# A change to a kernel

A Trainium2 kernel in Tile for eight cores. Each change is traced through the code before it is run; then its result is given, and at the end why.

## The inputs

From the reference program:

~~~python
kernel_name = 'mk_decoder_postln_d1_seqx_r8_7f6edc'
~~~

The reference program's inputs, by name, type and shape, before any split over the cores:

~~~text
x: bfloat16 [8, 256, 128]
ctx_1024: bfloat16 [8, 512, 128]
L0_attn_W_DKV: bfloat16 [128, 32]
L0_attn_W_UK: bfloat16 [32, 128]
L0_attn_W_UV: bfloat16 [32, 128]
L0_attn_W_UQ: bfloat16 [128, 128]
L0_attn_W_O: bfloat16 [128, 128]
L0_xattn_w_q: bfloat16 [128, 128]
L0_xattn_w_k: bfloat16 [128, 128]
L0_xattn_w_v: bfloat16 [128, 128]
L0_xattn_w_o: bfloat16 [128, 128]
L0_ffn_Wg: bfloat16 [128, 8]
L0_ffn_W1: bfloat16 [8, 128, 256]
L0_ffn_W2: bfloat16 [8, 256, 128]
~~~

## The kernel

This version passes the check below.

~~~python
import concourse.bass as bass
import concourse.tile as tile
from concourse import mybir
F32 = mybir.dt.float32
BF = mybir.dt.bfloat16
F16 = mybir.dt.float16
FR = mybir.dt.float32r
ACT = mybir.ActivationFunctionType
OP = mybir.AluOpType
EN = mybir.EngineType
AX = mybir.AxisListType
NH, HD, D, T, TK = 16, 8, 128, 256, 512
NE, HID = 8, 256
SCALE = HD ** -0.5
def input_shard_spec():
    return {
        "x": (("core_a", "core_b", "hbm"), None, None),
        "ctx_1024": (("core_a", "core_b", "hbm"), None, None),
    }
def kernel(tc, ins, outs):
    nc = tc.nc
    x, ctx = ins["x"], ins["ctx_1024"]
    out = outs[0]
    with (
        tc.sbuf_pool(name="const", bufs=1) as cp,
        tc.sbuf_pool(name="work", bufs=2) as wp,
        tc.sbuf_pool(name="pbuf", bufs=4) as pp,
        tc.psum_pool(name="ps_s", bufs=2) as ps_s,
        tc.psum_pool(name="ps_v", bufs=1) as ps_v,
        tc.psum_pool(name="ps_m", bufs=3) as ps_m,
    ):
        def misc(dt=F32):
            return ps_m.tile([128, 512], dt, name="m")
        x3 = cp.tile([128, 2, D], BF, name="x3")
        with tc.manual_schedule(engines={EN.PE, EN.Activation, EN.DVE, EN.Pool}):
            body(tc, nc, ins, x, ctx, x3, cp, wp, pp, ps_s, ps_v, misc)
        every = cp.tile([128, 8, 2, D], BF, name="every")
        with tc.collective(replica_groups=[list(range(8))], shared_outs=[every[:]], sems=1) as cc:
            (recv,) = cc.sems
            n = cc.remote_dma_broadcast_einops(every[:].rearrange("p r t d -> p r (t d)"),
                                               x3[:].rearrange("p t d -> p (t d)"), remote_sem=recv,
                                               repeat="R p f -> S p R f")
            cc.wait_inc(recv, n, acquire=[every[:]])
        nc.sync.dma_start(out=out[:, :, :].rearrange("r (t p) d -> p r t d", p=128), in_=every[:])
def body(tc, nc, ins, x, ctx, x3, cp, wp, pp, ps_s, ps_v, misc):
    def load(q, name, src, shape):
        t = cp.tile(shape, BF, name=name)
        q.dma_start(out=t[:], in_=src)
        return t
    xs = load(nc.sync, "xs", x[0].rearrange("(t p) d -> p t d", p=128), [128, 2, D])
    wdkv = load(nc.scalar, "wdkv", ins["L0_attn_W_DKV"][:, :], [128, 32])
    wuq = load(nc.scalar, "wuq", ins["L0_attn_W_UQ"][:, :], [128, 128])
    uks = ins["L0_attn_W_UK"][:, :].unsqueeze(0).broadcast_to([2, 32, 128])
    wuk = load(nc.sync, "wuk", uks, [64, 128])
    uvs = ins["L0_attn_W_UV"][:, :].unsqueeze(0).broadcast_to([2, 32, 128])
    wuv = load(nc.sync, "wuv", uvs, [64, 128])
    cs = load(nc.sync, "cs", ctx[0].rearrange("(t p) d -> p t d", p=128), [128, 4, D])
    raw = {}
    for nm in ("w_k", "w_v"):
        raw[nm] = load(nc.sync, "raw_" + nm, ins["L0_xattn_" + nm][:, :], [128, 128])
    wo1 = load(nc.sync, "wo1", ins["L0_attn_W_O"][:, :], [128, 128])
    for nm in ("w_q", "w_o"):
        raw[nm] = load(nc.sync, "raw_" + nm, ins["L0_xattn_" + nm][:, :], [128, 128])
    wg = load(nc.sync, "wg", ins["L0_ffn_Wg"][:, :], [128, NE])
    w1 = load(nc.sync, "w1", ins["L0_ffn_W1"].rearrange("e d h -> d e h"), [128, NE, HID])
    w2 = load(nc.sync, "w2", ins["L0_ffn_W2"].rearrange("e (c p) d -> p e c d", p=128), [128, NE, 2, D])
    ones = cp.tile([128, 512], BF, name="ones")
    nc.vector.memset(ones[:], 1.0)
    dummy = cp.tile([128, 1], F32, name="dummy")
    nc.scalar.activation(dummy[:], ones[:, 0:1], ACT.Exp)
    ident = cp.tile([128, 128], BF, name="ident")
    nc.gpsimd.affine_select(out=ident[:], in_=ones[:, 0:128], pattern=[[-1, 128]], base=0,
                            channel_multiplier=1, compare_op=OP.is_equal, fill=0.0)
    warm = ps_v.tile([128, NH, 10], F32, name="pv")
    warmf = warm[:].rearrange("p h d -> p (h d)")
    for i in range(14):
        nc.tensor.matmul(warmf[:, 0:160], lhsT=ones[:, 0:128], rhs=ones[:, 0:160], start=True, stop=True)
    maskn = cp.tile([128, 4, 128], BF, name="maskn")
    nc.vector.memset(maskn[:], 0.0)
    nc.gpsimd.affine_select(out=maskn[:], in_=maskn[:], pattern=[[0, 4], [1, 128]], base=0,
                            channel_multiplier=-1, compare_op=OP.is_ge, fill=-1e30)
    nhalf = cp.tile([128, 1], F32, name="nhalf")
    nc.vector.memset(nhalf[:], -0.5)
    mc = cp.tile([64, 1], F32, name="mc")
    nc.vector.memset(mc[0:32], 0.0)
    nc.vector.memset(mc[32:64], -1.0)
    qb1 = [cp.tile([128, 4, 4, 128], F16, name=f"qb1_{t}") for t in range(2)]
    nc.vector.memset(qb1[0][:], 0.0)
    va1 = cp.tile([128, 2, NH, 10], FR, name="va1")
    nc.vector.tensor_copy(va1[:].rearrange("p t h d -> p (t h) d")[:, :, 8:10],
                          ones[:, 0:1].unsqueeze(2).broadcast_to([128, 2 * NH, 2]))
    mq = cp.tile([128, 1], F32, name="mq")
    mk = cp.tile([128, 1], F32, name="mk")
    idv = ident[:].rearrange("p (g a b d) -> p g a b d", g=4, a=2, b=2)
    nc.vector.tensor_reduce(mq[:], idv[:, :, :, 1], axis=AX.XYZ, op=OP.add, negate=True)
    nc.vector.tensor_reduce(mk[:], idv[:, :, 1].rearrange("p g b d -> p g (b d)"), axis=AX.XY, op=OP.add, negate=True)
    wd2 = cp.tile([128, 2, 32], BF, name="wd2")
    nc.vector.tensor_copy(wd2[:], wdkv[:].unsqueeze(1).broadcast_to([128, 2, 32]))
    xT = cp.tile([128, T], BF, name="xT")
    pt = misc(BF)
    for t in range(2):
        nc.tensor.transpose(pt[:, t * 128:(t + 1) * 128], xs[:, t, :], ident[:])
    nc.vector.tensor_copy(xT[:], pt[:, 0:T])
    def quad(eng, w, name):
        n = w.shape[0]
        wx = cp.tile([n, 512], BF, name=name)
        eng.tensor_copy(wx[:].rearrange("p (h r d) -> p h r d", h=16, r=4),
                        w[:].rearrange("p (h d) -> p h d", d=8).unsqueeze(2).broadcast_to([n, 16, 4, 8]))
        return wx
    wuqx = quad(nc.vector, wuq, "wuqx")
    wukx = quad(nc.gpsimd, wuk, "wukx")
    def split(ps, dst, m, name):
        hi = wp.tile(list(ps.shape), F16, name="hi" + name)
        nc.scalar.copy(hi[:], ps)
        nc.vector.scalar_tensor_tensor(dst, hi[:], m, ps, op0=OP.mult, op1=OP.add)
    pc = misc()
    nc.tensor.matmul(pc[0:64, 0:T], lhsT=wd2[:].rearrange("p r c -> p (r c)"), rhs=xT[:], start=True, stop=True)
    ch = cp.tile([64, T], F16, name="ch")
    q1 = cp.tile([128, 2, 512], F16, name="q1")
    k1 = cp.tile([128, 2, 512], F16, name="k1")
    def proj(dst, w, src):
        for s in range(4):
            nc.tensor.matmul(dst[:, s * 128:(s + 1) * 128], lhsT=w[:, s * 128:(s + 1) * 128], rhs=src, start=True, stop=True)
    def blockdiag(dst, src, engs):
        for g in range(4):
            engs[g].tensor_copy(dst[32 * g:32 * g + 32, :, g, :],
                                src[32 * g:32 * g + 32, :].rearrange("p (s q) -> p s q", s=4))
    pq0 = misc()
    proj(pq0, wuqx, xT[:, 0:128])
    split(pc[0:64, 0:T], ch[:], mc[:], "c")
    split(pq0[:], q1[:, 0], mq[:], "q0")
    pk0 = misc()
    proj(pk0, wukx, ch[:, 0:128])
    pqk = ps_s.tile([128, 2, 512], F32, name="s")
    proj(pqk[:, 0], wukx, ch[:, 128:256])
    proj(pqk[:, 1], wuqx, xT[:, 128:256])
    v, p = nc.vector, nc.gpsimd
    blockdiag(qb1[0], q1[:, 0], [v, v, v, v])
    split(pk0[:], k1[:, 0], mk[:], "k0")
    pv_ = misc()
    for t in range(2):
        nc.tensor.matmul(pv_[:, t * 128:(t + 1) * 128], lhsT=ch[:, t * 128:(t + 1) * 128], rhs=wuv[:],
                         start=True, stop=True)
    def self_unit(t, kt, half):
        def S():
            ps = ps_s.tile([128, 2, 512], F32, name="s")
            pe_mask = t == 0
            if pe_mask:
                for b in range(2):
                    nc.tensor.matmul(ps[:, b], lhsT=ident[:], rhs=maskn[:].rearrange("p s q -> p (s q)"),
                                     start=True, stop=False, skip_group_check=True)
            for b in range(2):
                s = half * 2 + b
                nc.tensor.matmul(ps[:, b], lhsT=k1[:, kt, s * 128:(s + 1) * 128],
                                 rhs=qb1[t][:, s].rearrange("p g q -> p (g q)"),
                                 start=not pe_mask, stop=True, skip_group_check=True)
            return ps
        return dict(S=S, dt=FR, va=va1, kt=kt, h0=8 * half, mask=(t == kt and t == 1))
    k2 = cp.tile([128, TK], F16, name="k2")
    va2 = cp.tile([128, 4, NH, 9], F16, name="va2")
    qb2 = [cp.tile([128, NH, 128], F16, name=f"qb2_{t}") for t in range(2)]
    def cross_unit(t, kt, half):
        def S():
            ps = ps_s.tile([128, 2, 512], F32, name="s")
            for b in range(2):
                h = half * 8 + b * 4
                nc.tensor.matmul(ps[:, b], lhsT=k2[:, kt * 128:(kt + 1) * 128],
                                 rhs=qb2[t][:, h:h + 4].rearrange("p h q -> p (h q)"), start=True, stop=True)
            return ps
        return dict(S=S, dt=BF, va=va2, kt=kt, h0=8 * half, mask=False)
    class Attn:
        def __init__(self, units, nv):
            self.units, self.nv, self.pv, self.ns, self.np, self.ne = units, nv, None, 0, 0, 0
            self.ps, self.pt = {}, {}
        def S(self):
            self.ps[self.ns] = self.units[self.ns]["S"]()
            self.ns += 1
        def E(self):
            i = self.ne
            self.ne += 1
            u = self.units[i]
            pt = pp.tile([128, 8, 128], u["dt"], name="pt")
            ps = self.ps.pop(i)
            nc.scalar.activation(pt[:].rearrange("p h q -> p (h q)"), ps[:].rearrange("p b f -> p (b f)"),
                                 ACT.Exp, scale=SCALE)
            if u["mask"]:
                nc.gpsimd.affine_select(out=pt[:], in_=pt[:], pattern=[[0, 8], [1, 128]], base=0,
                                        channel_multiplier=-1, compare_op=OP.is_ge, fill=0.0)
            self.pt[i] = pt
        def PV(self):
            i = self.np
            self.np += 1
            u = self.units[i]
            if i == 0:
                self.pv = ps_v.tile([128, NH, self.nv], F32, name="pv")
            pt = self.pt.pop(i)
            for j in range(8):
                nc.tensor.matmul(self.pv[:, u["h0"] + j], lhsT=pt[:, j], rhs=u["va"][:, u["kt"], u["h0"] + j],
                                 start=i == 0 and j == 0, stop=i == len(self.units) - 1, skip_group_check=True)
    def layer_norm(y, dst):
        st = wp.tile([128, 6], F32, name="st")
        nc.vector.bn_stats(st[:], y)
        mv = wp.tile([128, 2], F32, name="mv")
        nc.vector.bn_aggr(mv[:], st[:])
        ve = wp.tile([128, 1], F32, name="ve")
        nc.vector.tensor_scalar(ve[:], mv[:, 1:2], 1e-5, None, op0=OP.add)
        rs = wp.tile([128, 1], F32, name="rs")
        nc.gpsimd.tensor_tensor(rs[:], ve[:], nhalf[:], op=OP.pow)
        nc.vector.tensor_scalar(dst, y, mv[:, 0:1], rs[:], op0=OP.subtract, op1=OP.mult)
    identr = cp.tile([128, 128], FR, name="identr")
    identf = cp.tile([128, 128], F32, name="identf")
    identh = cp.tile([128, 128], F16, name="identh")
    wo1r = cp.tile([128, 128], FR, name="wo1r")
    woT = cp.tile([128, 128], FR, name="woT")
    wgf = cp.tile([128, NE], F32, name="wgf")
    wq4 = cp.tile([128, 4, 128], F16, name="wq4")
    x1f = cp.tile([128, 2, D], F32, name="x1f")
    x2f = cp.tile([128, 2, D], F32, name="x2f")
    def attn_out(at, wo, res, idn, dst):
        pv = at.pv
        rc = wp.tile([128, NH], F32, name="rc")
        nc.vector.reciprocal(rc[:], pv[:, :, 8])
        ct = wp.tile([128, NH, 8], FR, name="ct")
        nc.vector.tensor_tensor(ct[:], pv[:, :, 0:8], rc[:].unsqueeze(2).broadcast_to([128, NH, 8]), op=OP.mult)
        py = misc()
        nc.tensor.matmul(py[:, 0:128], lhsT=idn, rhs=res, start=True, stop=False)
        yield
        pt = misc(FR)
        nc.tensor.transpose(pt[:, 0:128], ct[:].rearrange("p h d -> p (h d)"), identr[:])
        ctT = wp.tile([128, 128], FR, name="ctT")
        nc.vector.tensor_copy(ctT[:], pt[:, 0:128])
        yield
        nc.tensor.matmul(py[:, 0:128], lhsT=ctT[:], rhs=wo, start=False, stop=True)
        layer_norm(py[:, 0:128], dst)
        yield
    def cross_q(t):
        pt = misc()
        nc.tensor.transpose(pt[:, 0:128], x1f[:, t], identf[:])
        x1T = wp.tile([128, 128], F16, name="x1T")
        nc.vector.tensor_copy(x1T[:], pt[:, 0:128])
        yield
        pq = misc()
        for s in range(4):
            nc.tensor.matmul(pq[:, s * 128:(s + 1) * 128], lhsT=wq4[:, s], rhs=x1T[:], start=True, stop=True)
        q2 = wp.tile([128, 512], F16, name="q2")
        nc.vector.tensor_copy(q2[:], pq[:])
        for j in range(4):
            nc.vector.tensor_copy(qb2[t][32 * j:32 * j + 32, 4 * j:4 * j + 4, :],
                                  q2[32 * j:32 * j + 32, :].rearrange("p (s q) -> p s q", s=4))
        yield
    def cross_setup():
        nc.vector.tensor_copy(identr[:], ident[:])
        nc.vector.tensor_copy(wo1r[:], wo1[:])
        cxT = cp.tile([128, TK], BF, name="cxT")
        pt = misc(BF)
        for t in range(4):
            nc.tensor.transpose(pt[:, t * 128:(t + 1) * 128], cs[:, t, :], ident[:])
        nc.vector.tensor_copy(cxT[:], pt[:])
        yield
        pw = misc(BF)
        for i, nm in enumerate(("w_k", "w_v", "w_q", "w_o")):
            nc.tensor.transpose(pw[:, i * 128:(i + 1) * 128], raw[nm][:], ident[:])
        wkv = cp.tile([128, 2, 128], BF, name="wkv")
        nc.vector.tensor_copy(wkv[:].rearrange("p a b -> p (a b)"), pw[:, 0:256])
        nc.vector.tensor_copy(woT[:], pw[:, 384:512])
        for i in range(4):
            nc.vector.tensor_copy(wq4[:, i].rearrange("p (j i d) -> p j i d", j=4, i=4)[:, :, i],
                                  pw[:, 256:384].rearrange("p (j i d) -> p j i d", j=4, i=4)[:, :, i])
        yield
        pk = misc()
        nc.tensor.matmul(pk[:], lhsT=wkv[:, 0], rhs=cxT[:], start=True, stop=True)
        nc.scalar.copy(k2[:], pk[:])
        yield
        pv = misc()
        for t in range(4):
            nc.tensor.matmul(pv[:, t * 128:(t + 1) * 128], lhsT=cxT[:, t * 128:(t + 1) * 128], rhs=wkv[:, 1],
                             start=True, stop=True)
        nc.scalar.copy(va2[:, :, :, 0:8], pv[:].rearrange("p (t h d) -> p t h d", t=4, h=NH))
        nc.vector.tensor_copy(identf[:], ident[:])
        nc.vector.tensor_copy(identh[:], ident[:])
        yield
    top2 = cp.tile([128, 8], F32, name="top2")
    def moe(t):
        tail = t == 1
        pt = misc()
        nc.tensor.transpose(pt[:, 0:128], x2f[:, t], identf[:])
        x2T = wp.tile([128, 128], F16, name="x2T")
        x2Tf = wp.tile([128, 128], F32, name="x2Tf")
        if tail:
            nc.scalar.copy(x2T[:], pt[:, 0:128])
        else:
            nc.vector.tensor_copy(x2T[:], pt[:, 0:128])
        nc.vector.tensor_copy(x2Tf[:], pt[:, 0:128])
        yield
        pl = misc()
        nc.tensor.matmul(pl[:, 0:NE], lhsT=x2Tf[:], rhs=wgf[:], start=True, stop=True)
        lg = wp.tile([128, NE], F32, name="lg")
        nc.vector.tensor_copy(lg[:], pl[:, 0:NE])
        top = wp.tile([128, 8], F32, name="top")
        nc.vector.max(top[:], lg[:])
        nm = wp.tile([128, 1], F32, name="nm")
        nc.vector.tensor_scalar(nm[:], top[:, 0:1], -1.0, None, op0=OP.mult)
        ex = wp.tile([128, NE], F32, name="ex")
        z = wp.tile([128, 1], F32, name="z")
        nc.scalar.activation(ex[:], lg[:], ACT.Exp, bias=nm[:], accum_out=z[:])
        nc.vector.tensor_copy(top2[:, 0:2], top[:, 0:2])
        rep = wp.tile([128, 8], F32, name="rep")
        nc.vector.match_replace(rep[:], top2[:], lg[:], 1e30)
        h2 = wp.tile([128, NE, 2, 128], BF, name="h2")
        u = wp.tile([128, NE, 2, 128], BF, name="u")
        def hidden(j):
            ph = misc()
            for e in range(2):
                for c in range(2):
                    nc.tensor.matmul(ph[:, (e * 2 + c) * 128:(e * 2 + c + 1) * 128],
                                     lhsT=w1[:, 2 * j + e, c * 128:(c + 1) * 128], rhs=x2T[:], start=True, stop=True)
            uv = u[:, 2 * j:2 * j + 2].rearrange("p e c t -> p (e c t)")
            hv = h2[:, 2 * j:2 * j + 2].rearrange("p e c t -> p (e c t)")
            if tail and j != 1:
                nc.scalar.activation(uv, ph[:], ACT.Relu)
                nc.vector.tensor_tensor(hv, uv, uv, op=OP.mult)
            else:
                nc.vector.tensor_scalar(uv, ph[:], 0.0, None, op0=OP.max)
                if tail:
                    nc.scalar.activation(hv, uv, ACT.Square)
                else:
                    nc.gpsimd.tensor_tensor(hv, uv, uv, op=OP.mult)
        hidden(0)
        yield
        em = wp.tile([128, NE], F32, name="em")
        s12 = wp.tile([128, 1], F32, name="s12")
        nc.vector.scalar_tensor_tensor(em[:], rep[:], 1e29, ex[:], op0=OP.is_gt, op1=OP.mult, accum_out=s12[:])
        den = wp.tile([128, 1], F32, name="den")
        nc.vector.scalar_tensor_tensor(den[:], z[:], 1e-8, s12[:], op0=OP.mult, op1=OP.add)
        rd = wp.tile([128, 1], F32, name="rd")
        nc.vector.reciprocal(rd[:], den[:])
        ce = wp.tile([128, NE], F32, name="ce")
        nc.vector.tensor_scalar(ce[:], em[:], rd[:], None, op0=OP.mult)
        hidden(1)
        yield
        hidden(2)
        yield
        hidden(3)
        yield
        ys = wp.tile([128, NE, 128], BF, name="ys")
        py = misc()
        nc.tensor.matmul(py[:, 0:128], lhsT=identf[:], rhs=x2f[:, t], start=True, stop=False, skip_group_check=True)
        for b in range(2):
            pe_ = misc()
            for e in range(4):
                for c in range(2):
                    nc.tensor.matmul(pe_[:, e * 128:(e + 1) * 128], lhsT=h2[:, 4 * b + e, c], rhs=w2[:, 4 * b + e, c],
                                     start=e == 0 and c == 0, stop=c == 1, skip_group_check=True)
            if tail and b == 1:
                for e in range(4):
                    nc.scalar.activation(ys[:, 4 + e], pe_[:, e * 128:(e + 1) * 128], ACT.Copy, scale=ce[:, 4 + e:5 + e])
            else:
                nc.vector.tensor_tensor(ys[:, 4 * b:4 * b + 4], pe_[:].rearrange("p (e d) -> p e d", e=4),
                                        ce[:, 4 * b:4 * b + 4].unsqueeze(2).broadcast_to([128, 4, 128]), op=OP.mult)
            yield
        for e in range(NE):
            nc.tensor.matmul(py[:, 0:128], lhsT=ident[:], rhs=ys[:, e], start=False, stop=e == NE - 1,
                             skip_group_check=True)
        layer_norm(py[:, 0:128], x3[:, t])
        yield
    a0 = Attn([self_unit(0, 0, h) for h in range(2)], 10)
    a1 = Attn([self_unit(1, kt, h) for kt in (1, 0) for h in range(2)], 10)
    c0 = Attn([cross_unit(0, kt, h) for kt in range(4) for h in range(2)], 9)
    c1 = Attn([cross_unit(1, kt, h) for kt in range(4) for h in range(2)], 9)
    def chain(*gens):
        for g in gens:
            yield from g
    def step(g, n=1):
        for _ in range(n):
            next(g, None)
    setup = cross_setup()
    a0.S()
    split(pqk[:, 0], k1[:, 1], mk[:], "k1")
    split(pqk[:, 1], q1[:, 1], mq[:], "q1")
    a0.E()
    nc.vector.tensor_copy(va1[:, :, :, 0:8], pv_[:, 0:256].rearrange("p (t h d) -> p t h d", t=2, h=NH))
    nc.vector.memset(qb1[1][:], 0.0)
    blockdiag(qb1[1], q1[:, 1], [v, v, v, v])
    a0.S()
    a0.E()
    step(setup)
    a0.PV()
    a1.S()
    a1.E()
    nc.vector.memset(wq4[:], 0.0)
    nc.vector.memset(va2[:], 1.0)
    for t in range(2):
        nc.gpsimd.memset(qb2[t][:], 0.0)
    a0.PV()
    step(setup)
    out0 = chain(attn_out(a0, wo1r[:], xs[:, 0], ident[:], x1f[:, 0]), cross_q(0))
    a1.S()
    a1.E()
    step(out0)
    step(setup)
    step(out0)
    a1.PV()
    a1.S()
    a1.E()
    step(out0)
    step(setup)
    a1.PV()
    a1.S()
    a1.E()
    step(out0)
    a1.PV()
    step(out0)
    a1.PV()
    nc.vector.memset(top2[:], 3e38)
    nc.vector.tensor_copy(wgf[:], wg[:])
    out1 = chain(attn_out(a1, wo1r[:], xs[:, 1], ident[:], x1f[:, 1]), cross_q(1))
    c0.S()
    for i in range(8):
        c0.E()
        (c0 if i < 7 else c1).S()
        if i:
            c0.PV()
        step(out1)
    out2 = chain(attn_out(c0, woT[:], x1f[:, 0], identf[:], x2f[:, 0]), moe(0))
    for i in range(8):
        c1.E()
        if i == 0:
            c0.PV()
        if i < 7:
            c1.S()
        if i:
            c1.PV()
        step(out2, 2)
    step(out2, 20)
    c1.PV()
    out3 = chain(attn_out(c1, woT[:], x1f[:, 1], identf[:], x2f[:, 1]), moe(1))
    step(out3, 40)
~~~

## The check

Each version is built for the chip and then run in the instruction-level simulator with its race detector on. The run must end, and the outputs must be finite and agree with the reference within bounds. A version can fail by a data race, a semaphore race, a deadlock, NaN or inf, wrong values, a read of memory that it has not written, or a refusal by the build. The simulator fills memory that was never written with NaN and refuses most reads of bytes that still belong to an earlier tile. Tile gives a tile its slot at its first write; tiles of one tag take their slots in the order in which the code first writes them, while other ready work may be reordered; a deadlock over slots is found when the kernel is built. The race detector takes semaphore waits and drains, with what follows from them, as order. Queue order serves between TensorE's matmuls and transposes, except in the row-tile case below; on another engine it does not order a compute instruction's write after an earlier compute instruction's read, whatever the distance. It also counts as data races, when nothing orders them, two engines on one PSUM bank and 32-partition quadrant, reads included; two matmuls from different row tiles of one tiling mode into one bank and quadrant; and two Pool instructions in which different Q7 cores both read or both write the same 16 partitions, the cores being counted from each operand's start partition. A wait on an engine's compute instruction covers its earlier compute instructions. Most reads of SBUF or PSUM bytes last written under another tensor's name are refused, padding included.

## Change 1, to the kernel above

~~~diff
--- before.py
+++ after.py
@@ -26,8 +26,8 @@
         tc.sbuf_pool(name="work", bufs=2) as wp,
         tc.sbuf_pool(name="pbuf", bufs=4) as pp,
         tc.psum_pool(name="ps_s", bufs=2) as ps_s,
-        tc.psum_pool(name="ps_v", bufs=1) as ps_v,
-        tc.psum_pool(name="ps_m", bufs=3) as ps_m,
+        tc.psum_pool(name="ps_v", bufs=2) as ps_v,
+        tc.psum_pool(name="ps_m", bufs=2) as ps_m,
     ):
         def misc(dt=F32):
             return ps_m.tile([128, 512], dt, name="m")
@@ -71,10 +71,11 @@
     ident = cp.tile([128, 128], BF, name="ident")
     nc.gpsimd.affine_select(out=ident[:], in_=ones[:, 0:128], pattern=[[-1, 128]], base=0,
                             channel_multiplier=1, compare_op=OP.is_equal, fill=0.0)
-    warm = ps_v.tile([128, NH, 10], F32, name="pv")
-    warmf = warm[:].rearrange("p h d -> p (h d)")
-    for i in range(14):
-        nc.tensor.matmul(warmf[:, 0:160], lhsT=ones[:, 0:128], rhs=ones[:, 0:160], start=True, stop=True)
+    warm = ps_v.tile([128, 512], F32, name="pv")
+    def heat(n, cols=512):
+        for _ in range(n):
+            nc.tensor.matmul(warm[:, 0:cols], lhsT=ones[:, 0:128], rhs=ones[:, 0:cols], start=True, stop=True)
+    heat(5)
     maskn = cp.tile([128, 4, 128], BF, name="maskn")
     nc.vector.memset(maskn[:], 0.0)
     nc.gpsimd.affine_select(out=maskn[:], in_=maskn[:], pattern=[[0, 4], [1, 128]], base=0,
@@ -86,14 +87,18 @@
     nc.vector.memset(mc[32:64], -1.0)
     qb1 = [cp.tile([128, 4, 4, 128], F16, name=f"qb1_{t}") for t in range(2)]
     nc.vector.memset(qb1[0][:], 0.0)
-    va1 = cp.tile([128, 2, NH, 10], FR, name="va1")
-    nc.vector.tensor_copy(va1[:].rearrange("p t h d -> p (t h) d")[:, :, 8:10],
-                          ones[:, 0:1].unsqueeze(2).broadcast_to([128, 2 * NH, 2]))
+    vz = cp.tile([128, 2, 2, 2, 2, 2, 32], FR, name="vz")
+    zeros = cp.tile([128, 1], BF, name="zeros")
+    nc.vector.memset(zeros[:], 0.0)
     mq = cp.tile([128, 1], F32, name="mq")
     mk = cp.tile([128, 1], F32, name="mk")
     idv = ident[:].rearrange("p (g a b d) -> p g a b d", g=4, a=2, b=2)
     nc.vector.tensor_reduce(mq[:], idv[:, :, :, 1], axis=AX.XYZ, op=OP.add, negate=True)
     nc.vector.tensor_reduce(mk[:], idv[:, :, 1].rearrange("p g b d -> p g (b d)"), axis=AX.XY, op=OP.add, negate=True)
+    k2 = cp.tile([128, TK], F16, name="k2")
+    va2 = cp.tile([128, 4, NH, 9], F16, name="va2")
+    qb2 = [cp.tile([128, NH, 128], F16, name=f"qb2_{t}") for t in range(2)]
+    wq4 = cp.tile([128, 4, 128], F16, name="wq4")
     wd2 = cp.tile([128, 2, 32], BF, name="wd2")
     nc.vector.tensor_copy(wd2[:], wdkv[:].unsqueeze(1).broadcast_to([128, 2, 32]))
     xT = cp.tile([128, T], BF, name="xT")
@@ -121,26 +126,39 @@
     def proj(dst, w, src):
         for s in range(4):
             nc.tensor.matmul(dst[:, s * 128:(s + 1) * 128], lhsT=w[:, s * 128:(s + 1) * 128], rhs=src, start=True, stop=True)
-    def blockdiag(dst, src, engs):
+    def blockdiag(t, half):
         for g in range(4):
-            engs[g].tensor_copy(dst[32 * g:32 * g + 32, :, g, :],
-                                src[32 * g:32 * g + 32, :].rearrange("p (s q) -> p s q", s=4))
+            nc.vector.tensor_copy(qb1[t][32 * g:32 * g + 32, 2 * half:2 * half + 2, g, :],
+                                  q1[32 * g:32 * g + 32, t, half * 256:half * 256 + 256].rearrange(
+                                      "p (s q) -> p s q", s=2))
     pq0 = misc()
     proj(pq0, wuqx, xT[:, 0:128])
     split(pc[0:64, 0:T], ch[:], mc[:], "c")
-    split(pq0[:], q1[:, 0], mq[:], "q0")
+    h0, h1 = slice(0, 256), slice(256, 512)
+    split(pq0[:, h0], q1[:, 0, h0], mq[:], "q")
     pk0 = misc()
     proj(pk0, wukx, ch[:, 0:128])
     pqk = ps_s.tile([128, 2, 512], F32, name="s")
     proj(pqk[:, 0], wukx, ch[:, 128:256])
     proj(pqk[:, 1], wuqx, xT[:, 128:256])
-    v, p = nc.vector, nc.gpsimd
-    blockdiag(qb1[0], q1[:, 0], [v, v, v, v])
-    split(pk0[:], k1[:, 0], mk[:], "k0")
+    split(pk0[:, h0], k1[:, 0, h0], mk[:], "k")
+    blockdiag(0, 0)
+    split(pq0[:, h1], q1[:, 0, h1], mq[:], "q")
+    split(pk0[:, h1], k1[:, 0, h1], mk[:], "k")
+    blockdiag(0, 1)
     pv_ = misc()
     for t in range(2):
         nc.tensor.matmul(pv_[:, t * 128:(t + 1) * 128], lhsT=ch[:, t * 128:(t + 1) * 128], rhs=wuv[:],
                          start=True, stop=True)
+    p = nc.gpsimd
+    p.tensor_copy(vz[:].rearrange("p t h b r c d -> p (t h b r c d)"), zeros[:].broadcast_to([128, 2048 // 2]))
+    for b in range(2):
+        p.tensor_copy(vz[:, :, :, b, 1, b, :].rearrange("p t h d -> p (t h) d"),
+                      ones[:, 0:128].rearrange("p (a d) -> p a d", a=4))
+    p.memset(qb1[1][:], 0.0)
+    p.memset(wq4[:], 0.0)
+    p.memset(va2[:], 1.0)
+    p.memset(qb2[0][:], 0.0)
     def self_unit(t, kt, half):
         def S():
             ps = ps_s.tile([128, 2, 512], F32, name="s")
@@ -155,10 +173,7 @@
                                  rhs=qb1[t][:, s].rearrange("p g q -> p (g q)"),
                                  start=not pe_mask, stop=True, skip_group_check=True)
             return ps
-        return dict(S=S, dt=FR, va=va1, kt=kt, h0=8 * half, mask=(t == kt and t == 1))
-    k2 = cp.tile([128, TK], F16, name="k2")
-    va2 = cp.tile([128, 4, NH, 9], F16, name="va2")
-    qb2 = [cp.tile([128, NH, 128], F16, name=f"qb2_{t}") for t in range(2)]
+        return dict(S=S, dt=FR, kt=kt, half=half, mask=(t == kt and t == 1))
     def cross_unit(t, kt, half):
         def S():
             ps = ps_s.tile([128, 2, 512], F32, name="s")
@@ -169,8 +184,8 @@
             return ps
         return dict(S=S, dt=BF, va=va2, kt=kt, h0=8 * half, mask=False)
     class Attn:
-        def __init__(self, units, nv):
-            self.units, self.nv, self.pv, self.ns, self.np, self.ne = units, nv, None, 0, 0, 0
+        def __init__(self, units):
+            self.units, self.pv, self.ns, self.np, self.ne = units, None, 0, 0, 0
             self.ps, self.pt = {}, {}
         def S(self):
             self.ps[self.ns] = self.units[self.ns]["S"]()
@@ -191,9 +206,22 @@
             i = self.np
             self.np += 1
             u = self.units[i]
+            pt = self.pt.pop(i)
+            if "half" in u:
+                if i == 0:
+                    self.pv = {}
+                hf = u["half"]
+                first = hf not in self.pv
+                if first:
+                    self.pv[hf] = ps_v.tile([128, 512], F32, name="pv")
+                last = all(w["half"] != hf for w in self.units[i + 1:])
+                for b in range(2):
+                    nc.tensor.matmul(self.pv[hf][:], lhsT=vz[:, u["kt"], hf, b].rearrange("p r c d -> p (r c d)"),
+                                     rhs=pt[:, 4 * b:4 * b + 4].rearrange("p h q -> p (h q)"),
+                                     start=first and b == 0, stop=last and b == 1)
+                return
             if i == 0:
-                self.pv = ps_v.tile([128, NH, self.nv], F32, name="pv")
-            pt = self.pt.pop(i)
+                self.pv = ps_v.tile([128, NH, 9], F32, name="pv")
             for j in range(8):
                 nc.tensor.matmul(self.pv[:, u["h0"] + j], lhsT=pt[:, j], rhs=u["va"][:, u["kt"], u["h0"] + j],
                                  start=i == 0 and j == 0, stop=i == len(self.units) - 1, skip_group_check=True)
@@ -210,12 +238,27 @@
     identr = cp.tile([128, 128], FR, name="identr")
     identf = cp.tile([128, 128], F32, name="identf")
     identh = cp.tile([128, 128], F16, name="identh")
-    wo1r = cp.tile([128, 128], FR, name="wo1r")
     woT = cp.tile([128, 128], FR, name="woT")
     wgf = cp.tile([128, NE], F32, name="wgf")
-    wq4 = cp.tile([128, 4, 128], F16, name="wq4")
     x1f = cp.tile([128, 2, D], F32, name="x1f")
     x2f = cp.tile([128, 2, D], F32, name="x2f")
+    wo1m = cp.tile([128, 4, 128], FR, name="wo1m")
+    def self_norm(pv, ctn, hf):
+        rc = wp.tile([64, 512], F32, name="rcs")
+        nc.vector.reciprocal(rc[:], pv[64:128, :])
+        nc.vector.tensor_tensor(ctn[64 * hf:64 * hf + 64, :], pv[0:64, :], rc[:], op=OP.mult)
+    def self_out(at, t, dst):
+        ctn = wp.tile([128, 512], FR, name="ctn")
+        self_norm(at.pv[0], ctn, 0)
+        yield
+        py = misc()
+        nc.tensor.matmul(py[:, 0:128], lhsT=ident[:], rhs=xs[:, t], start=True, stop=False)
+        self_norm(at.pv[1], ctn, 1)
+        yield
+        for g in range(4):
+            nc.tensor.matmul(py[:, 0:128], lhsT=ctn[:, g * 128:(g + 1) * 128], rhs=wo1m[:, g], start=False, stop=g == 3)
+        layer_norm(py[:, 0:128], dst)
+        yield
     def attn_out(at, wo, res, idn, dst):
         pv = at.pv
         rc = wp.tile([128, NH], F32, name="rc")
@@ -250,7 +293,11 @@
         yield
     def cross_setup():
         nc.vector.tensor_copy(identr[:], ident[:])
-        nc.vector.tensor_copy(wo1r[:], wo1[:])
+        for g in range(4):
+            m = wp.tile([128, 1], F32, name="gm")
+            nc.vector.tensor_reduce(m[:], ident[:].rearrange("p (s g d) -> p s g d", s=4, g=4)[:, :, g], axis=AX.XY,
+                                    op=OP.add)
+            nc.gpsimd.tensor_scalar(wo1m[:, g], wo1[:], m[:], None, op0=OP.mult)
         cxT = cp.tile([128, TK], BF, name="cxT")
         pt = misc(BF)
         for t in range(4):
@@ -363,10 +410,10 @@
                              skip_group_check=True)
         layer_norm(py[:, 0:128], x3[:, t])
         yield
-    a0 = Attn([self_unit(0, 0, h) for h in range(2)], 10)
-    a1 = Attn([self_unit(1, kt, h) for kt in (1, 0) for h in range(2)], 10)
-    c0 = Attn([cross_unit(0, kt, h) for kt in range(4) for h in range(2)], 9)
-    c1 = Attn([cross_unit(1, kt, h) for kt in range(4) for h in range(2)], 9)
+    a0 = Attn([self_unit(0, 0, h) for h in range(2)])
+    a1 = Attn([self_unit(1, kt, h) for h in range(2) for kt in (1, 0)])
+    c0 = Attn([cross_unit(0, kt, h) for kt in range(4) for h in range(2)])
+    c1 = Attn([cross_unit(1, kt, h) for kt in range(4) for h in range(2)])
     def chain(*gens):
         for g in gens:
             yield from g
@@ -375,30 +422,27 @@
             next(g, None)
     setup = cross_setup()
     a0.S()
+    a0.E()
     split(pqk[:, 0], k1[:, 1], mk[:], "k1")
     split(pqk[:, 1], q1[:, 1], mq[:], "q1")
-    a0.E()
-    nc.vector.tensor_copy(va1[:, :, :, 0:8], pv_[:, 0:256].rearrange("p (t h d) -> p t h d", t=2, h=NH))
-    nc.vector.memset(qb1[1][:], 0.0)
-    blockdiag(qb1[1], q1[:, 1], [v, v, v, v])
+    for b in range(2):
+        nc.vector.tensor_copy(vz[:, :, :, b, 0, b, :],
+                              pv_[:, 0:256].rearrange("p (t h b d) -> p t h b d", t=2, h=2, b=2)[:, :, :, b])
     a0.S()
     a0.E()
-    step(setup)
+    blockdiag(1, 0)
+    blockdiag(1, 1)
     a0.PV()
     a1.S()
     a1.E()
-    nc.vector.memset(wq4[:], 0.0)
-    nc.vector.memset(va2[:], 1.0)
-    for t in range(2):
-        nc.gpsimd.memset(qb2[t][:], 0.0)
+    step(setup)
     a0.PV()
-    step(setup)
-    out0 = chain(attn_out(a0, wo1r[:], xs[:, 0], ident[:], x1f[:, 0]), cross_q(0))
+    out0 = chain(self_out(a0, 0, x1f[:, 0]), cross_q(0))
     a1.S()
     a1.E()
-    step(out0)
+    nc.gpsimd.memset(qb2[1][:], 0.0)
+    step(out0, 2)
     step(setup)
-    step(out0)
     a1.PV()
     a1.S()
     a1.E()
@@ -409,11 +453,12 @@
     a1.E()
     step(out0)
     a1.PV()
+    step(setup)
     step(out0)
     a1.PV()
     nc.vector.memset(top2[:], 3e38)
     nc.vector.tensor_copy(wgf[:], wg[:])
-    out1 = chain(attn_out(a1, wo1r[:], xs[:, 1], ident[:], x1f[:, 1]), cross_q(1))
+    out1 = chain(self_out(a1, 1, x1f[:, 1]), cross_q(1))
     c0.S()
     for i in range(8):
         c0.E()
~~~

### Trace

1. Hunks in order.
 - Pools: `ps_v` goes 1→2 slots, `ps_m` 3→2.
 - Warm-up: `warm` becomes [128, 512], written by `heat(5)`.
 - `va1` is replaced by `vz` [128,2,2,2,2,2,32] FR plus `zeros`. `k2`, `va2`, `qb2`, `wq4` are declared earlier.
 - `blockdiag(t, half)` copies half of `q1`. The `q0`/`k0` splits are halved under tags `hiq`, `hik`.
 - Pool now fills `vz`, `qb1[1]`, `wq4`, `va2`, `qb2[0]`.
 - The self-attention `PV` takes a transposed form, with one `pv` tile per half.
 - `self_norm`, `self_out`, `wo1m` replace `attn_out` with `wo1r` for self attention; `cross_setup` builds `wo1m`.
 - `a1` unit order becomes half-major.
 - The driver moves `step(setup)` and `step(out0)` calls; `out0` and `out1` use `self_out`.

2. PSUM space. `ps_s` has 2 slots of two banks, `ps_v` 2 of one, `ps_m` 2 of one: 4 + 2 + 2 = 8 banks. The Trainium skill's PSUM page gives 8 banks of 2 KiB per partition. It fits exactly.

3. Can two `m` slots block the start? `pt` takes slot 0, `pc` slot 1, `pq0` slot 0 after the `xT` copy. `pk0` needs `pc` gone, and `split(pc[0:64, 0:T], ch[:], ...)` is written before `proj(pk0, ...)`. `pv_` needs `pq0` gone; both `q` splits precede it. The first setup tile needs `pk0` gone; both `k` splits precede it. No cycle here. Later, `self_out` holds `py` while setup takes one other slot and frees it in the same step; `moe` holds `py` plus one `pe_`. Two slots suffice.

4. `pv` slots. `warm` takes slot 0, `a0.pv[0]` slot 1, `a0.pv[1]` slot 0. `a1.pv[0]` needs the reciprocal and multiply of `self_norm(at.pv[0], ctn, 0)`, in the first `out0` step, which precedes the first `a1.PV()`. `a1.pv[1]` is first written at the third `a1.PV()`, after the second `out0` step. `c0.pv` is first written at i=1, after `step(out1)` at i=0; `c1.pv` comes after both `out1` norms. Closed by these orders.

5. `vz` contents. The free size is 2·2·2·2·2·32 = 1024, equal to `2048 // 2`. Strides are d 1, c 32, r 64, b 128, h 256, t 512, so `(t h)` merges. For each b, r=1,c=b gets ones and r=0,c=b gets the four heads' V columns; everything else stays zero from the `zeros` copy. `lhsT=vz[:, kt, hf, b]` has 128 columns: outputs 0–63 are values, 64–127 sums. All 1024 elements are written before the first `a0.PV()`.

6. Does the transposed result pair correctly with `wo1m`? Column block g holds scores of head 8·hf+4·b+g, while row 64·hf+32·b+8·g'+d holds V of head index g'. Only g'=g is wanted. `wo1m[:, g]` keeps rows whose g' is g through the reduction of `ident` over s and d. Summing four matmuls over g gives the right projection. `reciprocal` reads one PSUM input and the multiply reads one PSUM and one SBUF input, both legal on VectorE. Pool's `tensor_scalar` on `wo1m` touches only SBUF.

7. Accumulation. For `a0`, each half has one unit: `start` at b=0, `stop` at b=1. For `a1` with half-major order, half 0 has units 0 and 1, half 1 has units 2 and 3; `first` and `last` follow. Each half has its own bank, so no `first_mm` clears another group.

8. The driver. `cross_setup` has four yields: #1 `wo1m`, `cxT`; #2 `pw`, `woT`, `wq4`; #3 `k2`; #4 `va2`, then `nc.vector.tensor_copy(identf[:], ident[:])`. `self_out` has three yields and `cross_q` two.
 New order, with unchanged lines filled in from the full kernel:
 - after the first `a1.E()`: setup #1;
 - after the second `a1.E()`: `step(out0, 2)` = out0 #1, #2; then setup #2; then `a1.PV()`;
 - after the third `a1.E()`: out0 #3, setup #3, `a1.PV()`;
 - after the fourth `a1.E()`: out0 #4, `a1.PV()`, the added setup #4, out0 #5.

9. Question: is anything that setup #4 writes read by out0 #4? Out0 #4 resumes `self_out` past its last yield, and `chain` enters `cross_q(0)` up to its first yield. That runs `nc.tensor.transpose(pt[:, 0:128], x1f[:, t], identf[:])`. The only write of `identf` in the kernel is in setup #4, which is issued two calls later. In the kernel before the change, setup #1 and #2 ran earlier, so #4 came right after out0 #3, before the transpose. Now the read precedes the first write of `identf` in program order.

10. Could some ordering rescue it? Dependencies are tracked from the access history, so a read with no earlier write gets no read-after-write edge; the later copy becomes a write after that read. Tile also gives a tile its slot at its first write, so at the transpose `identf` owns no written bytes. PE is in the `manual_schedule` set, and nothing shown moves the copy ahead. The suspicion stands.

11. Remaining reads in the driver. `wo1m` comes from setup #1, before out0 #3. `wq4` is filled in setup #2 after the Pool memset, before out0 #5. `qb2[0]` is cleared by Pool before `cross_q(0)`, and `qb2[1]` before `cross_q(1)`. `k2` and `va2` are ready before `c0`. `identr` and `woT` precede `out2`. Only `identf` is early.

12. Weighing. The slot counts, accumulation flags and layout algebra close. The early read of `identf` is certain on every schedule, since generator order fixes it. It would appear as a read of memory never written under that name; a slotless read might instead be met by the builder as a refusal or a stuck allocation, which is less likely. The forecast is a failure by unwritten read at the transpose in `cross_q(0)`.

Verdict before the run: it reads memory that it has not written, or goes out of bounds (chance of passing: 3 in 100).

### Result

The version read memory that it had not written, or went out of bounds.

~~~text
concourse.bass_interp.WorkerFailure: Worker process crashed during simulation: 1 (exit code 1), 2 (exit code 1), 3 (exit code 1), 4 (exit code 1), 5 (exit code 1), 6 (exit code 1), 7 (exit code 1), 8 (exit code 1)
Worker 1 raised RuntimeError: Attempt to read data for sbuf tensor identf_249 (id: 51) accessed memory that's uninitialized
(The other workers' errors are in this exception's `raised`, and on stderr.)
~~~

## Trying a fix

Step 9 found it: `identf_249` is `identf`, read uninitialized by the transpose in `cross_q(0)`, before the fourth `step(setup)`. A repair must write it earlier; the first `cross_setup` segment, beside `identr`, needs only `ident` and leaves the change's new driver order intact.

~~~diff
--- before.py
+++ after.py
@@ -294,4 +294,5 @@
     def cross_setup():
         nc.vector.tensor_copy(identr[:], ident[:])
+        nc.vector.tensor_copy(identf[:], ident[:])
         for g in range(4):
             m = wp.tile([128, 1], F32, name="gm")
@@ -324,5 +325,4 @@
                              start=True, stop=True)
         nc.scalar.copy(va2[:, :, :, 0:8], pv[:].rearrange("p (t h d) -> p t h d", t=4, h=NH))
-        nc.vector.tensor_copy(identf[:], ident[:])
         nc.vector.tensor_copy(identh[:], ident[:])
         yield
~~~

The first `step(setup)` precedes the creation of `out0`, so the copy into `identf` comes before every transpose and matmul that reads it. No tile, slot or instruction is added; PSUM stays at eight banks. The other setup products still precede their readers. What remains is a fault past the crash point, in `self_out`'s values or a race between engines, which the early stop could have hidden; the recounted layouts and slot orders make that unlikely. Chance of passing: 90 in 100.

The patched version passed the check.

The run confirms that with `identf` written in the first setup segment the version passes; the patched version was not run on a chip. The patch cures the fault, since the transpose now follows a real write. It gives up no part of the change, only placing one more vector copy ahead of the `wo1m` reductions. Moving the fourth `step(setup)` ahead of the fourth `out0` step is another place to mend, untested.

## Why change 1 failed

The deciding rule, from the check, is that bytes must be written before most reads of them, here the transpose's read of its identity operand; a dependency is built from earlier accesses, so a copy issued later cannot serve the read. Before the change, the last segment of `cross_setup` was issued ahead of `cross_q(0)`, and call order alone protected the read.

A chip would be harmed: the Trainium skill's TensorE page makes a transpose a product with the identity operand, so leftover SBUF bytes that do not happen to form the identity would give a wrong `x1T`. Not run on a chip.

The trace in hindsight. Step 9 decided it, on the call order listed in step 8. Recounts agree: eight PSUM banks, 1024 `vz` elements, four `cross_setup` yields, three in `self_out` and two in `cross_q`. The result settles step 12's doubt whether the builder would refuse the slotless read: the build finished and the simulator raised the error. The patched version keeps the same slot counts, `vz` layout and accumulation flags and passes, which agrees with steps 2 to 7.

To carry over. When calls that advance interleaved generators are moved, list each generator's segments in the new order and check that every tile a segment reads has been written by code issued before the read. A tile written as a side line in a late setup segment is the one to look for.
